# A change to a kernel

A Trainium2 kernel in raw Bass. Each change is traced through the code before it is run; then its result is given, and at the end why.

## The inputs

From the reference program:

~~~python
kernel_name = 'mk_flamingo_gated_d1_seqx_r4_47a221'
~~~

The reference program's inputs, by name, type and shape:

~~~text
x: float32 [8, 512, 256]
ctx_1024: float32 [8, 512, 256]
mask_Bx1x1xS2_ff0: float32 [8, 1, 1, 512]
g_xattn: float32 [1]
g_ffn: float32 [1]
L0_xattn_cq_w: float32 [256, 256]
L0_xattn_cq_b: float32 [256]
L0_xattn_ck_w: float32 [256, 256]
L0_xattn_ck_b: float32 [256]
L0_xattn_cv_w: float32 [256, 256]
L0_xattn_cv_b: float32 [256]
L0_xattn_co_w: float32 [256, 256]
L0_xattn_co_b: float32 [256]
L0_xattn_co_g: float32 [256]
L0_xattn_co_be: float32 [256]
L0_xattn_sq_w: float32 [256, 256]
L0_xattn_sq_b: float32 [256]
L0_xattn_sk_w: float32 [256, 256]
L0_xattn_sk_b: float32 [256]
L0_xattn_sv_w: float32 [256, 256]
L0_xattn_sv_b: float32 [256]
L0_xattn_so_w: float32 [256, 256]
L0_xattn_so_b: float32 [256]
L0_xattn_so_g: float32 [256]
L0_xattn_so_be: float32 [256]
L0_xattn_fi_w: float32 [256, 1024]
L0_xattn_fi_b: float32 [1024]
L0_xattn_fo_w: float32 [1024, 256]
L0_xattn_fo_b: float32 [256]
L0_xattn_fo_g: float32 [256]
L0_xattn_fo_be: float32 [256]
L0_ffn_rms_weight: float32 [256]
L0_ffn_gate_w: float32 [8, 256]
L0_ffn_w1: float32 [8, 896, 256]
L0_ffn_w2: float32 [8, 256, 896]
L0_ffn_w3: float32 [8, 896, 256]
~~~

## The kernel

This version passes the check below. Parts that the changes do not touch are left out, as marked.

~~~python
import concourse.bass as bass
from concourse import mybir
from contextlib import ExitStack
F32 = mybir.dt.float32
F32R = mybir.dt.float32r
BF16 = mybir.dt.bfloat16
U32 = mybir.dt.uint32
I32 = mybir.dt.int32
ALU = mybir.AluOpType
ACT = mybir.ActivationFunctionType
AX = mybir.AxisListType
P = 128
B, S, D = 8, 512, 256
H, DH = 16, 16
F = 1024
I = 896
NE = 8
QT = S // P
KD = D // P
KF = F // P
NP_ = H // 2
G = 4
NG = H // G
# ... lines 24 to 29 left out
GR = GT * P
T = B * S
STEPS = (2 * T + NE * (GR - 1)) // GR
STEPS += STEPS % 2
# ... lines 34 to 40 stand in the diff
BLOCK = 64
# ... lines 42 to 59 stand in the diff
    name = name.strip("<>")
    return name[:-1] if name[-1].isdigit() else name
def present(name, before, after, after2):
    if name.startswith("<"):
        return bool(before)
    if name.startswith(">>"):
        if not after2:
            return False
        return after2[0] or kind_of(name) not in ("ctx", "norm")
# ... lines 69 to 91 left out
def positive(count):
    return not isinstance(count, int) or count > 0
def split_products(hi_l, lo_l, hi_r, lo_r):
    return [(hi_l, hi_r), (hi_l, lo_r), (lo_l, hi_r)]
def attention_phase(nc, ctx, A, scratch):
    sb = lambda name, shape, dt=F32: ctx.enter_context(nc.sbuf_tensor(name, shape, dt))
    sem = lambda name: ctx.enter_context(nc.semaphore(name))
    ident = A["ident"]
# ... lines 100 to 103 left out
    col_of = lambda l, what, mt: cols[:, 6 * l + 2 * what + mt:6 * l + 2 * what + mt + 1]
    K, V, O = 1, 2, 3
    neg_half = sb("neg_half", [P, QT])
# ... lines 107 to 113 stand in the diff
            nc.sbuf_tensor("mask_hi", [B + 1, S], F32R) as mask_hi, \
            nc.sbuf_tensor("mask_lo", [B + 1, S], F32R) as mask_lo, \
            nc.psum_tensor("folded", [P, 2, D], F32) as folded, \
            nc.semaphore("weights_in") as weights_in, nc.semaphore("hi_made") as hi_made, \
            nc.semaphore("cleared") as cleared, nc.semaphore("spread") as spread, \
            nc.semaphore("fold_mm") as fold_mm, nc.semaphore("mask_raw_in") as mask_raw_in, \
            nc.semaphore("mask_hi_made") as mask_hi_made, \
            nc.semaphore("mask_lo_made") as mask_lo_made, \
            nc.semaphore("mask_zero") as mask_zero, nc.semaphore("ones_made") as ones_made, \
            nc.semaphore("mask_kept") as mask_kept, nc.Block() as block:
        @block.sync
        def _(sp):
# ... lines 126 to 132 left out
            sp.dma_start(scratch["masks"][0], mask_hi[:, :].bitcast(F32)).then_inc(mask_kept, 16)
            sp.wait_ge(mask_lo_made, 1)
            sp.dma_start(scratch["masks"][1], mask_lo[:, :].bitcast(F32)).then_inc(mask_kept, 16)
            sp.wait_ge(weights_in, 16 * (2 + len(ATTN_ROWS)))
            sp.wait_ge(mask_kept, 32)
        @block.vector
# ... lines 139 to 145 stand in the diff
            for row in (32, 96):
                dve.memset(qst[row:row + 32, :, :, :].bitcast(F32), 1.0)
            dve.wait_ge(mask_raw_in, 16)
            dve.tensor_scalar(mask_hi[:, :], mask_raw[:, :], 1 / SCALE, None, ALU.mult) \
# ... lines 150 to 155 left out
            for l in range(2):
                for k in range(KD):
                    dve.tensor_copy(v_bias[:, KD * l + k], col_of(l, 2, k).to_broadcast([P, P])) \
                        .then_inc(spread, 1)
# ... lines 160 to 169 left out
        def _(pe):
            pe.wait_ge(spread, 2 * KD)
            for l in range(2):
                for k in range(KD):
                    ins = pe.matmul(folded[:, l], v_bias[:, KD * l + k], w_raw[:, 4 * l + O, k],
                                    start=k == 0, stop=k == KD - 1)
            ins.then_inc(fold_mm, 1)
        @block.gpsimd
        def _(pool):
            pool.memset(kst[32:64, :, :, :].bitcast(F32), 1.0).then_inc(ones_made, 1)
            pool.wait_ge(ones_made, 1)
            pool.memset(kst[96:128, :, :, :].bitcast(F32), 1.0).then_inc(ones_made, 1)
            pool.wait_ge(ones_made, 2)
            for j in range(1, 8, 2):
                pool.wait_ge(hi_made, j + 1)
                pool.tensor_tensor(w_lo[:, j], w_raw[:, j], w_hi[:, j].bitcast(F32), ALU.subtract)
    parts = sb("parts", [P, 2, 2, S], F32R)
    staged = sb("staged", [P, STAGES, S])
    probs = A["spare"]
    a_hi = sb("a_hi", [P, KD, S], F32R)
    a_lo = sb("a_lo", [P, KD, S], F32R)
    ctx_hi = sb("ctx_hi", [P, KD, S], F32R)
# ... lines 192 to 204 stand in the diff
    var_eps = sb("var_eps", [P, 2, QT])
    rstd = sb("rstd", [P, 2, QT])
    settled = sb("settled", [P, 1])
    rden = sb("rden", [P, QT, G])
    ps = ctx.enter_context(nc.psum_tensor("ps", [P, 8, S], F32))
    SCORE, MAXIMA, OUT, MISC = 0, SCORE_BANKS, SCORE_BANKS + MAX_BANKS, SCORE_BANKS + MAX_BANKS + 1
    x_in, ctx_in, mask_in = sem("x_in"), sem("ctx_in"), sem("mask_in")
    x_stats, x_aggr, x_var, x_root, x_normed = (sem("x_" + n) for n in LN_STEPS)
    tr_ctx, ctx_up, ctx_hi_made, ctx_lo_made = (
        sem(n) for n in ("tr_ctx", "ctx_up", "ctx_hi_made", "ctx_lo_made"))
    tr_in, in_up, in_hi_made, in_lo_made = (
        sem(n) for n in ("tr_in", "in_up", "in_hi_made", "in_lo_made"))
    qk_mm, qk_up, qk_hi_made, qk_lo_made = (
        sem(n) for n in ("qk_mm", "qk_up", "qk_hi_made", "qk_lo_made"))
    tb_mm, tb_up, c_hi_made, c_lo_made = (
        sem(n) for n in ("tb_mm", "tb_up", "c_hi_made", "c_lo_made"))
# ... lines 221 to 228 stand in the diff
                                          ("ev_made", "at_tr", "rden_made", "at_norm"))
    o_mm, sum_made = sem("o_mm"), sem("sum_made")
    res_made, gain_made, shift_made, stored = (
        sem(n) for n in ("res_made", "gain_made", "shift_made", "stored"))
    t_stats, t_aggr, t_var, t_root, t_normed = (sem("t_" + n) for n in LN_STEPS)
# ... lines 234 to 258 left out
    def max_bank(m, par):
        return MAXIMA + (m + par * 64) % MAX_BANKS
# ... lines 261 to 265 left out
    def max_place(m):
        return m // 16, m // 8 % 2, m // 2 % 4, m % 2
    with nc.Block() as block:
# ... lines 269 to 280 stand in the diff
                    sp.wait_ge(tr_ctx, b * KD)
                sp.dma_start(ctx_tok[:, :, :], A["ctx"][b]).then_inc(ctx_in, 16)
            def load_mask(u, par, cross, b):
# ... lines 284 to 288 left out
                src = scratch["masks"][:, which:which + 1, :] if isinstance(which, int) \
                    else scratch["masks"][:, bass.ds(which, 1), :]
                for half in range(2):
                    row = BLOCK * half + MASK_ROW
                    sp.dma_start(kst[row:row + 2, par, :, :].bitcast(F32),
                                 src.to_broadcast([2, NP_, S])).then_inc(mask_in, 16)
# ... lines 295 to 300 left out
            def load_stack(u, par, kq, mt):
# ... lines 302 to 304 left out
                for slot, part in enumerate(STACKED[kq]):
                    src = scratch["parts"][kq, mt, part].rearrange("(a h d) n -> h d a n", a=4, h=2)
                    for half in range(2):
                        row = BLOCK * half + DH * slot
# ... lines 309 to 324 stand in the diff
                    .then_inc(stored, 16)
            def start(now, after):
# ... lines 327 to 332 stand in the diff
                    for kq in range(2):
# ... lines 334 to 367 stand in the diff
                sp.dma_start(A["fo_raw"], A["fo_w"]).then_inc(A["gelu_weights_in"], 16)
                store(u, *now)
            run(sp, start, period, end)
            sp.wait_ge(stored, 16 * 2 * B)
        @block.gpsimd
        def _(pool):
            def spread_row(name):
                return rows[name][:, :].unsqueeze(1).to_broadcast([P, QT, D])
            def root(n, var, done, count):
                pool.wait_ge(var, count)
                pool.tensor_tensor(rstd[:, n], var_eps[:, n], neg_half[:, :], ALU.pow) \
                    .then_inc(done, 1)
                pool.wait_ge(done, count)
            def split(hi, lo, stage, up, hi_made, lo_made, count):
                pool.wait_ge(up, count)
                pool.tensor_copy(hi, staged[:, stage]).then_inc(hi_made, 1)
                pool.wait_ge(hi_made, count)
                pool.tensor_tensor(lo, staged[:, stage], hi.bitcast(F32), ALU.subtract) \
                    .then_inc(lo_made, 1)
            def item(name, stage, u, cross, b):
# ... lines 388 to 404 left out
                          qk_lo_made, u * 4 + 2 * n + what + 1)
                elif kind == "tb":
                    if positive(2 * u):
# ... lines 408 to 439 stand in the diff
                        pool.tensor_scalar(sum_tok[:, qt], sum_tok[:, qt], mv[:, 1, qt, 0:1],
                                           rstd[:, 1, qt:qt + 1], ALU.subtract, ALU.mult) \
                            .then_inc(t_normed, 1)
                    pool.wait_ge(t_normed, u * QT + QT)
                    pool.tensor_tensor(sum_tok[:, :, :], sum_tok[:, :, :],
                                       spread_row("co_g" if cross else "so_g"), ALU.mult) \
                        .then_inc(gain_made, 1)
                    pool.wait_ge(gain_made, u + 1)
                    pool.tensor_tensor(sum_tok[:, :, :], sum_tok[:, :, :],
                                       spread_row("co_be" if cross else "so_be"), ALU.add) \
# ... lines 450 to 457 stand in the diff
                        item(name, places.get(name), 0, *now)
            def period(u, par, now, before, after, after2):
                places = {name: stage for slot in period_banks(before, after, after2)
                          for name, _, stage in slot}
                for name in POOL_ITEMS:
                    if present(name, before, after, after2):
# ... lines 464 to 481 left out
        def _(act):
            held = {}
            def up(ready, done, count, bank, stage, name, u, b, bias=None):
                act.wait_ge(ready, count)
# ... lines 486 to 488 left out
                if bias is None:
                    act.activation(staged[:, stage], ps[:, bank], ACT.Copy).then_inc(done, 1)
# ... lines 491 to 493 left out
            def item(name, bank, stage, u, cross, b, par):
# ... lines 495 to 502 left out
                elif kind in ("k", "q"):
                    what = "kq".index(kind)
                    up(qk_mm, qk_up, u * 4 + 2 * n + what + 1, bank, stage, name, u, b,
                       col_of(0 if cross else 1, what, n))
                elif kind == "v":
                    act.wait_ge(v_mm, u * 2 + n + 1)
# ... lines 509 to 519 stand in the diff
                    if name[0] == ">":
                        item(name[1:], bank, stage, 1, *after, 1)
                    else:
                        item(name, bank, stage, 0, *now, 0)
            def outputs(u, g):
                act.wait_ge(pv_mm, u * (NG * QT) + QT * g + QT)
                act.activation(ev[:, :], ps[:, OUT], ACT.Copy).then_inc(ev_made, 1)
# ... lines 527 to 531 left out
            def period(u, par, now, before, after, after2):
                banks = period_banks(before, after, after2)
                last = [(in_lo_made, (u + 2) * KD)] if after else []
                held.update({n: list(last) for n in range(STAGES)})
                late = []
                for s in range(SLOTS):
                    for half in range(2):
                        e = 2 * s + half
                        act.wait_ge(score_mm, u * 64 + e + 1)
                        if positive(u * (NG * QT) + (e - 8) // 4 + 1):
                            act.wait_ge(pv_mm, u * (NG * QT) + (e - 8) // 4 + 1)
                        act.activation(probs[:, e % 8], ps[:, score_bank(e, par)], ACT.Exp,
                                       scale=SCALE).then_inc(exp_made, 1)
                        if half == 0:
# ... lines 546 to 549 left out
                            late = []
                    if s % 8 == 1 and (s > 8 or before):
                        outputs(u if s > 8 else u - 1, (s // 8 - 1) % NG)
                    late = banks[s]
# ... lines 554 to 559 left out
        def _(dve):
            def item(name, bank, u, cross, b, par):
                kind, n = kind_of(name), int(name[-1])
                bank += MISC
                if kind == "at":
                    dve.wait_ge(at_tr, u * NG + n + 1)
                    src = ps[:, bank].rearrange("p (q j d) -> p q j d", q=QT, j=G)
                    if positive(u * NG + n):
                        dve.wait_ge(at_norm, u * NG + n)
                    dve.reciprocal(rden[:, :, :], src[:, :, :, DH]).then_inc(rden_made, 1)
                    dve.wait_ge(rden_made, u * NG + n + 1)
                    dve.tensor_tensor(
# ... lines 572 to 574 left out
                        ALU.mult).then_inc(at_norm, 1)
                elif kind == "o":
                    dve.wait_ge(o_mm, u * 2 + n + 1)
                    if n == 0:
                        dve.wait_ge(res_made, u + 1)
                        if positive(u):
# ... lines 581 to 590 stand in the diff
                    dve.bn_aggr(mv[:, n, qt], stats[:, n, qt]).then_inc(s_aggr, 1)
# ... lines 592 to 605 stand in the diff
                    dve.wait_ge(nz_made, u * NG + g - 1)
# ... lines 607 to 622 stand in the diff
                for s in range(SLOTS):
                    for name, bank, _ in late:
                        item(name.strip("<>"), bank, *whose(name, u, now, before, after, after2),
                             1 - par if name[0] in "<>" else par)
                    late = [n for n in banks[s] if kind_of(n[0]) in ("at", "o")]
                    for m in (2 * s + LEAD, 2 * s + LEAD + 1):
                        if m < 64:
# ... lines 630 to 639 stand in the diff
            taken = {n: [] for n in range(MISC_BANKS)}
            def frees(name, u, b):
                kind, n = kind_of(name), int(name[-1])
                return {"ctx": lambda: (ctx_up, b * KD + n + 1),
                        "in": lambda: (in_up, u * KD + n + 1),
                        "tb": lambda: (tb_up, u * KD + n + 1),
# ... lines 646 to 652 stand in the diff
                for qt in range(QT):
                    ins = pe.transpose(ps[:, bank, qt * P:(qt + 1) * P],
                                       src[:, qt, mt * P:(mt + 1) * P], ident[:, :])
                return ins
            def product(out, left, right):
                terms = [t for ls, rs in zip(left, right) for t in split_products(*ls, *rs)]
                for n, (l_, r_) in enumerate(terms):
                    ins = pe.matmul(out, l_, r_, start=n == 0, stop=n == len(terms) - 1)
                return ins
            def item(name, place, u, cross, b):
                for s, count in taken[place]:
                    pe.wait_ge(s, count)
# ... lines 665 to 669 left out
                key_side = (ctx_hi, ctx_lo) if cross else (a_hi, a_lo)
                if kind == "ctx":
                    pe.wait_ge(ctx_in, b * 16 + 16)
                    turn(bank, ctx_tok, n).then_inc(tr_ctx, 1)
                elif kind == "in":
                    if cross:
# ... lines 676 to 682 stand in the diff
                        pe.wait_ge(in_lo_made, u * KD + KD)
                        if cross:
                            pe.wait_ge(ctx_lo_made, b * KD + KD)
# ... lines 686 to 688 left out
                elif kind == "v":
                    for t in range(2):
                        c = slice((2 * n + t) * P, (2 * n + t + 1) * P)
                        ins = product(ps[:, bank, t * D:(t + 1) * D],
# ... lines 693 to 704 stand in the diff
                        ins = pe.transpose(ps[:, bank, qt * P:(qt + 1) * P],
                                           ev[:, qt * P:(qt + 1) * P], ident[:, :])
                    ins.then_inc(at_tr, 1)
                elif kind == "tb":
                    pe.wait_ge(at_norm, u * NG + 2 * n + 2)
                    turn(bank, at_tok, 0).then_inc(tb_mm, 1)
                elif kind == "o":
                    if n == 0:
                        pe.wait_ge(c_lo_made, u * KD + KD)
                    for t in range(2):
                        c = slice((2 * n + t) * P, (2 * n + t + 1) * P)
                        ins = product(ps[:, bank, t * D:(t + 1) * D],
                                      [(c_hi[:, k, c], c_lo[:, k, c]) for k in range(KD)],
                                      [w(O, k, slice(0, D)) for k in range(KD)])
                    ins.then_inc(o_mm, 1)
            def maximum(u, m, par):
                g, i, qt, half = max_place(m)
                pair = 2 * g + i
# ... lines 723 to 725 left out
                    if m == 0:
                        pe.wait_ge(mask_in, 32 * u + 32)
                before = last_in_bank(m, par, MAX_BANKS)
# ... lines 729 to 736 stand in the diff
                before = last_in_bank(e, par, SCORE_BANKS)
                if positive(u * 64 + before + 1):
                    pe.wait_ge(exp_made, u * 64 + before + 1)
                block = slice(BLOCK * half, BLOCK * half + SCORE_ROWS)
                pe.matmul(ps[:, score_bank(e, par)], kst[block, par, pair, kt * P:(kt + 1) * P],
                          qst[block, par, pair, :], start=True, stop=True).then_inc(score_mm, 1)
            def values(u, g, kt, par):
                pe.wait_ge(exp_made, u * 64 + 16 * g + 4 * kt + 4)
                if kt == 0:
                    if positive(u * NG + g):
                        pe.wait_ge(ev_made, u * NG + g)
                    if g == 0:
                        pe.wait_ge(v_made, u * 2 + 2)
                for j in range(G):
                    ins = pe.matmul(ps[32 * j:32 * j + 32, OUT], vaug[:, par, kt, G * g + j],
                                    probs[:, (4 * kt + j) % 8], start=kt == 0, stop=kt == QT - 1,
                                    tile_position=(0, 32 * j))
                ins.then_inc(pv_mm, 1)
            def start(now, after):
                for name, place, _ in start_banks():
                    if name[0] == ">":
                        item(name[1:], place, 1, *after)
                    else:
                        item(name, place, 0, *now)
                    for m in START_MAXIMA.get(name, ()):
                        maximum(0, m, 0)
            def end(u, now):
                values(u, NG - 1, QT - 1, u % 2)
# ... lines 765 to 775 stand in the diff
                    g, kt, i = s // 8, s // 2 % 4, s % 2
                    if s % 8 == 0:
                        pe.wait_ge(nm_in, 64 * (u * NG + g + 1))
                    for half in range(2):
                        score(u, 2 * s + half, par)
                    for m in (2 * s + LEAD, 2 * s + LEAD + 1):
# ... lines 782 to 793 left out
def gelu_phase(nc, ctx, A, scratch):
    sb = lambda name, shape, dt=F32: ctx.enter_context(nc.sbuf_tensor(name, shape, dt))
    sem = lambda name: ctx.enter_context(nc.semaphore(name))
    ident, topv, slots, tanh_g = A["ident"], A["topv"], A["slots"], A["tanh_g"]
# ... lines 798 to 807 left out
    before = sb("before", [P, P], BF16)
# ... lines 809 to 811 left out
    with nc.sbuf_tensor("gate_raw", [P, KD, NE], F32) as gate_raw, \
            nc.sbuf_tensor("g_raw", [P, 2], F32) as g_raw, \
            nc.semaphore("weights_in") as weights_in, \
            nc.semaphore("hi_made") as hi_made, \
            nc.semaphore("lo_made") as lo_made, \
            nc.semaphore("ones_made") as ones_made, \
            nc.semaphore("iota_made") as iota_made, \
            nc.semaphore("tanh_made") as tanh_made, \
# ... lines 820 to 859 left out
    resid = sb("g_resid", [P, 2, QT, D])
    x_tok = sb("gx_tok", [P, 2, QT, D])
# ... lines 862 to 871 left out
    stats = sb("g_stats", [P, 3, QT, 6])
    mv = sb("g_mv", [P, 3, QT, 2])
    var_eps = sb("g_var_eps", [P, 3, QT])
    rstd = sb("g_rstd", [P, 3, QT])
# ... lines 876 to 883 left out
    place = sb("place", [P, QT, NE])
# ... lines 885 to 888 left out
    ps = ctx.enter_context(nc.psum_tensor("ps_g", [P, 8, S], F32))
    FI, FO, MISC = 0, 2, 6
    BANK = {"hn0": 6, "hn1": 7, "lg": 6, "in0": 7, "rank": 6, "in1": 7}
    x2_in, x_in = [sem("x2_in0"), sem("x2_in1")], [sem("gx_in0"), sem("gx_in1")]
    tr_in, a_hi_made, a_lo_made = sem("g_tr_in"), sem("a_hi_made"), sem("a_lo_made")
    res_made = sem("g_res_made")
# ... lines 895 to 897 left out
    sum_made = sem("g_sum_made")
    s_stats, s_aggr, s_var, s_root, s_normed = (sem("s_" + n) for n in LN_STEPS)
# ... lines 900 to 905 left out
    stored = sem("g_stored")
# ... lines 907 to 923 left out
    with nc.Block() as block:
# ... lines 925 to 945 left out
        def _(pool):
# ... lines 947 to 950 left out
            def row(name):
# ... lines 952 to 1021 left out
        def _(dve):
# ... lines 1023 to 1031 left out
            def moments(n, src, in_stats, in_aggr, count):
                for qt in range(QT):
                    dve.bn_stats(stats[:, n, qt], src[:, qt]).then_inc(in_stats, 1)
                dve.wait_ge(in_stats, count * QT)
                dve.tensor_copy(settled[:, :], stats[:, n, 0, 0:1])
                for qt in range(QT):
                    dve.bn_aggr(mv[:, n, qt], stats[:, n, qt]).then_inc(in_aggr, 1)
                dve.wait_ge(in_aggr, count * QT)
# ... lines 1040 to 1191 left out
            def turn(bank, src, mt):
                for qt in range(QT):
                    ins = pe.transpose(ps[:, bank, qt * P:(qt + 1) * P],
                                       src[:, qt, mt * P:(mt + 1) * P], ident[:, :])
                return ins
# ... lines 1197 to 1269 left out
def expert_phase(nc, ctx, A, scratch):
    sb = lambda name, shape, dt=F32: ctx.enter_context(nc.sbuf_tensor(name, shape, dt))
    sem = lambda name: ctx.enter_context(nc.semaphore(name))
    ident, experts, running = A["ident"], A["experts"], A["running"]
# ... lines 1274 to 1278 left out
    ps = ctx.enter_context(nc.psum_tensor("ps_e", [P, 8, 512], F32))
    with nc.sbuf_tensor("steps_f", [P, STEPS], F32) as steps_f, \
# ... lines 1281 to 1297 left out
        def _(dve):
# ... lines 1299 to 1323 left out
            expert, begun, spare, inside, row = (found[:, m] for m in range(5))
# ... lines 1325 to 1372 left out
    x_in = [sem("x_in0"), sem("x_in1")]
# ... lines 1374 to 1394 left out
    with nc.Block() as block:
# ... lines 1396 to 1500 left out
        def _(pe):
            def turn_rows(i, n, k, mt):
# ... lines 1503 to 1506 left out
                for t in range(GT):
                    ins = pe.transpose(ps[:, 7, t * P:(t + 1) * P],
                                       x_raw[:, k, t, mt * P:(mt + 1) * P], ident[:, :])
                ins.then_inc(xt_mm, 1)
            def up(n, k, it):
# ... lines 1512 to 1514 left out
                for c in range(2):
# ... lines 1516 to 1521 left out
                    for m, (left, right) in enumerate(terms):
                        ins = pe.matmul(ps[:, 2 * slot + c, 0:GR], left, right, start=m == 0,
                                        stop=m == len(terms) - 1)
                    ins.then_inc(up_mm, 1)
            def down(n, k, it):
# ... lines 1527 to 1532 left out
                for t in range(GT):
# ... lines 1534 to 1536 left out
                    for m, (left, right) in enumerate(terms):
                        ins = pe.matmul(ps[:, 4 + t, 0:D], left, right, start=it == 0 and m == 0,
# ... lines 1539 to 1557 left out
def combine_phase(nc, ctx, A, scratch, out):
    sb = lambda name, shape, dt=F32: ctx.enter_context(nc.sbuf_tensor(name, shape, dt))
    sem = lambda name: ctx.enter_context(nc.semaphore(name))
# ... lines 1561 to 1567 left out
    gap_made, exp_made, share_made, sum_made, out_sent = (
        sem(n) for n in ("gap_made", "share_exp", "share_made", "sum_made", "out_sent"))
    with nc.Block() as block:
# ... lines 1571 to 1598 left out
        def _(dve):
# ... lines 1600 to 1611 left out
            for b in range(B):
# ... lines 1613 to 1615 left out
                for s in range(2):
                    if s:
                        dve.wait_ge(sum_made, QT * (2 * b + 1))
                    for qt in range(QT):
                        n = QT * b + qt
                        dve.scalar_tensor_tensor(res[:, k, qt], picked[:, k, s, qt],
                                                 share[:, 2 + s, n:n + 1], res[:, k, qt],
                                                 ALU.mult, ALU.add).then_inc(sum_made, 1)
def build(nc, A, out):
    with ExitStack() as ctx:
        sb = lambda name, shape, dt=F32: ctx.enter_context(nc.sbuf_tensor(name, shape, dt))
        A["ident"] = sb("ident", [P, P])
# ... lines 1628 to 1630 left out
        A["gelu_weights_in"] = ctx.enter_context(nc.semaphore("gelu_weights_in"))
# ... lines 1632 to 1638 left out
        xs = nc.dram_tensor("xs", [NE * CAP, D], F32).ap()
        eo = nc.dram_tensor("eo", [STEPS * GR, D], F32).ap()
        res = nc.dram_tensor("res", [B, P, QT, D], F32).ap()
# ... lines 1642 to 1650 stand in the diff
                ident = A["ident"]
                pool.memset(ident[:, :], 0.0).then_inc(ident_zero, 1)
                pool.wait_ge(ident_zero, 1)
                pool.affine_select(out=ident[:, :], in_=ident[:, :], compare_op=ALU.not_equal,
# ... lines 1655 to 1663 left out
def kernel(**inputs):
# ... lines 1665 to 1668 left out
    arrays, A = {}, {}
    def give(name, a):
        a = np.ascontiguousarray(a)
        arrays["in_" + name] = a
        A[name] = nc.dram_tensor("in_" + name, a.shape, mybir.dt.from_np(a.dtype),
# ... lines 1674 to 1701 left out
~~~

## The check

Each version is built for the chip and then run in the instruction-level simulator with its race detector on. The run must end, and the outputs must be finite and agree with the reference within bounds. A version can fail by a data race, a semaphore race, a deadlock, NaN or inf, wrong values, a read of memory that it has not written, or a refusal by the build. The simulator fills memory that was never written with NaN and refuses most reads of bytes that still belong to an earlier tile.

## Change 1, to the kernel above

~~~diff
--- before.py
+++ after.py
@@ -34,7 +34,7 @@
 CAP = T + GR
 SCORE_BANKS, MAX_BANKS, MISC_BANKS = 3, 2, 2
 SLOTS = NG * 2 * QT
-LEAD = 28
+LEAD = 36
 ATTN_ROWS = ["co_b", "co_g", "co_be", "so_b", "so_g", "so_be"]
 GELU_ROWS = ["fo_b", "fo_g", "fo_be", "rms"]
 LN_STEPS = ("stats", "aggr", "var", "root", "normed")
@@ -42,18 +42,17 @@
 MASK_ROW, MAX_ROW = 3 * DH, 3 * DH + 2
 MAX_ROWS, SCORE_ROWS = MASK_ROW + 2, MAX_ROW + 2
 STACKED = ((0, 1, 0), (0, 0, 1))
-PERIOD_ITEMS = {2: [">k0"], 3: ["<at3"], 4: ["nm1"], 5: [">q0"], 6: ["<tb1"], 8: ["<o0"],
-                10: ["<o1"], 11: ["at0"], 12: ["nm2"], 13: [">k1"], 15: [">q1"], 17: [">v0"],
-                19: ["at1"], 20: ["nm3"], 21: [">v1"], 22: ["tb0"], 24: [">>ctx0"],
-                25: [">>ctx1"], 27: ["at2"], 28: [">nm0"], 29: [">>in0"], 30: [">>in1"]}
+PERIOD_ITEMS = {0: [">k0"], 2: [">q0"], 4: ["<at3"], 6: ["<tb1"], 8: [">k1"], 10: [">q1"],
+                12: ["<o0"], 14: ["<o1"], 16: ["at0", ">>ctx0"], 18: [">v0"], 20: ["at1", ">>ctx1"],
+                22: ["tb0", ">>in0"], 24: [">v1"], 26: [">>in1"], 28: ["at2"]}
 START_ITEMS = ["ctx0", "ctx1", "in0", "in1", "k0", "q0", "k1", "q1", "v0", "v1", ">ctx0", ">ctx1",
-               ">in0", ">in1", "nm0"]
-START_MAXIMA = {">ctx1": range(0, 16), ">in1": range(16, 20), "nm0": range(20, LEAD)}
+               ">in0", ">in1"]
+START_MAXIMA = {">ctx1": range(0, 16), ">in1": range(16, LEAD)}
 END_ITEMS = ["at3", "tb1", "o0", "o1"]
 STAGED = ("ctx", "in", "k", "q", "tb")
-POOL_ITEMS = ["nz1", ">k0", ">q0", "<tb1", "nz2", ">resid", "<finish", "nz3", ">k1", ">q1",
-              ">>norm", "tb0", ">nz0", ">>ctx0", ">>ctx1", ">>in0", ">>in1"]
-STAGES = 3
+POOL_ITEMS = [">k0", ">q0", ">>norm", "<tb1", ">k1", ">q1", ">>ctx0", "<finish", ">>ctx1", "tb0",
+              ">>in0", ">>in1", ">>resid"]
+STAGES, KEPT = 3, 4
 POOL_LO, DVE_LO = (2, 3, 4, 5), (0, 1, 6, 7)
 ROUTE_STEPS = 24
 def kind_of(name):
@@ -107,7 +106,8 @@
     kst = sb("kst", [P, 2, NP_, S], F32R)
     qst = sb("qst", [P, 2, NP_, S], F32R)
     vaug = sb("vaug", [P, 2, QT, H, 2 * DH])
-    nz = sb("nz", [P, 2, QT, 32])
+    nz = sb("nz", [P, QT * 32])
+    nzt = sb("nzt", [P, 2, QT * 32])
     with nc.sbuf_tensor("w_raw", [P, 8, KD, D], F32) as w_raw, \
             nc.sbuf_tensor("v_bias", [P, 2 * KD, P], F32) as v_bias, \
             nc.sbuf_tensor("mask_raw", [B + 1, S], F32) as mask_raw, \
@@ -139,7 +139,7 @@
         def _(dve):
             dve.memset(mask_raw[:, :], 0.0).then_inc(mask_zero, 1)
             dve.memset(neg_half[:, :], -0.5)
-            dve.memset(nz[:, :, :, :], 0.0)
+            dve.memset(nz[:, :], 0.0)
             dve.memset(vaug[:, :, :, :, :], 0.0).then_inc(cleared, 1)
             dve.wait_ge(cleared, 1)
             dve.memset(vaug[:, :, :, :, DH:DH + 1], 1.0)
@@ -192,13 +192,11 @@
     ctx_lo = sb("ctx_lo", [P, KD, S], F32R)
     c_hi = sb("c_hi", [P, KD, S], F32R)
     c_lo = sb("c_lo", [P, KD, S], F32R)
-    x_tok = sb("x_tok", [P, QT, D])
+    x_tok = sb("x_tok", [P, KEPT, QT, D])
     ctx_tok = sb("ctx_tok", [P, QT, D])
-    resid = sb("resid", [P, 2, QT, D])
     at_tok = sb("at_tok", [P, QT, P])
     sum_tok = sb("sum_tok", [P, QT, D])
     ev = sb("ev", [P, S])
-    nm = sb("nm", [8, 2, S], F32R)
     nraw = sb("nraw", [P, 2, QT, 2, 2])
     stats = sb("stats", [P, 2, QT, 6])
     mv = sb("mv", [P, 2, QT, 2])
@@ -221,8 +219,8 @@
     k_out, q_out, k_in, q_in = (sem(n) for n in ("k_out", "q_out", "k_in", "q_in"))
     v_mm, v_made = sem("v_mm"), sem("v_made")
     max_mm, max_made = sem("max_mm"), sem("max_made")
-    nz_hi_made, nz_made, nm_tr, nm_up, nm_in = (
-        sem(n) for n in ("nz_hi_made", "nz_made", "nm_tr", "nm_up", "nm_in"))
+    nz_hi_made, nz_made, nz_turned, nm_out, nm_in = (
+        sem(n) for n in ("nz_hi_made", "nz_made", "nz_turned", "nm_out", "nm_in"))
     score_mm, exp_made = sem("score_mm"), sem("exp_made")
     pv_mm = sem("pv_mm")
     ev_made, at_tr, rden_made, at_norm = (sem(n) for n in
@@ -269,12 +267,11 @@
         @block.sync
         def _(sp):
             def load_x(u, cross, b):
-                if positive(u):
-                    sp.wait_ge(res_made, u)
-                    sp.wait_ge(tr_in, u * KD)
+                if u >= KEPT:
+                    sp.wait_ge(sum_made, 2 * (u - KEPT + 1))
                 if not cross:
-                    sp.wait_ge(stored, 16 * (u - 2))
-                sp.dma_start(x_tok[:, :, :], A["x"][b] if cross else scratch["x1"][b]) \
+                    sp.wait_ge(stored, 16 * ((b if b < 3 else 2 * b - 2) + 1))
+                sp.dma_start(x_tok[:, u % KEPT], A["x"][b] if cross else scratch["x1"][b]) \
                     .then_inc(x_in, 16)
             def load_ctx(b):
                 if positive(b * KD):
@@ -309,16 +306,23 @@
                         sp.dma_start(
                             (kst, qst)[kq][row:row + DH, par, 4 * mt:4 * mt + 4, :].bitcast(F32),
                             src[half]).then_inc((k_in, q_in)[kq], 16)
+            def keep_maxima(u, g):
+                sp.wait_ge(nz_turned, u * NG + g + 1)
+                if positive(u * NG + g - 1):
+                    sp.wait_ge(nm_in, 64 * (u * NG + g - 1))
+                sp.dma_start(scratch["maxima"][g % 2], nzt[:, g % 2, :]).then_inc(nm_out, 16)
             def load_maxima(u, par, g):
-                sp.wait_ge(nm_up, u * NG + g + 1)
+                sp.wait_ge(nm_out, 16 * (u * NG + g + 1))
                 if positive(u * NG + g):
                     sp.wait_ge(nm_in, 64 * (u * NG + g))
+                src = scratch["maxima"][g % 2].rearrange("(b z h i t) n -> z h i t b n", b=4, z=4,
+                                                              h=2, i=2)[0]
                 for half in range(2):
                     row = BLOCK * half + MAX_ROW
                     for i in range(2):
-                        r = 4 * half + 2 * i
-                        sp.dma_start(qst[row:row + 2, par, 2 * g + i, :].bitcast(F32),
-                                     nm[r:r + 2, g % 2, :].bitcast(F32)).then_inc(nm_in, 16)
+                        sp.dma_start(qst[row:row + 2, par, 2 * g + i, :]
+                                     .rearrange("p (b n) -> p b n", b=4).bitcast(F32),
+                                     src[half, i]).then_inc(nm_in, 16)
             def store(u, cross, b):
                 sp.wait_ge(shift_made, u + 1)
                 sp.dma_start(scratch["x1" if cross else "x2"][b], sum_tok[:, :, :]) \
@@ -327,6 +331,7 @@
                 load_x(0, *now)
                 load_ctx(0)
                 load_mask(0, 0, *now)
+                load_x(1, *after)
                 for mt in range(2):
                     for kq in range(2):
                         keep_parts(0, kq, mt)
@@ -334,34 +339,43 @@
                         load_stack(0, 0, kq, mt)
                     if mt == 0:
                         load_ctx(1)
-                        load_x(1, *after)
-                load_maxima(0, 0, 0)
+                for g in range(2):
+                    keep_maxima(0, g)
+                    load_maxima(0, 0, g)
             def period(u, par, now, before, after, after2):
-                if after2 and after2[0]:
-                    load_ctx(after2[1])
+                late = after2 and not after2[0] and before and before[1] == after2[1]
+                if after2:
+                    if after2[0]:
+                        load_ctx(after2[1])
+                    if not late:
+                        load_x(u + 2, *after2)
                 if after:
                     load_mask(u + 1, 1 - par, *after)
                     keep_parts(u + 1, 0, 0)
-                load_maxima(u, par, 1)
-                if after:
                     keep_parts(u + 1, 1, 0)
                     load_stack(u + 1, 1 - par, 0, 0)
+                keep_maxima(u, 2)
+                if after:
                     load_stack(u + 1, 1 - par, 1, 0)
-                if after2 and after2[0]:
-                    load_x(u + 2, *after2)
                 load_maxima(u, par, 2)
                 if after:
                     keep_parts(u + 1, 0, 1)
                     keep_parts(u + 1, 1, 1)
                     load_stack(u + 1, 1 - par, 0, 1)
+                keep_maxima(u, 3)
+                if after:
                     load_stack(u + 1, 1 - par, 1, 1)
+                load_maxima(u, par, 3)
+                if after:
+                    keep_maxima(u + 1, 0)
                 if before:
                     store(u - 1, *before)
-                load_maxima(u, par, 3)
-                if after2 and not after2[0]:
+                if late:
                     load_x(u + 2, *after2)
                 if after:
                     load_maxima(u + 1, 1 - par, 0)
+                    keep_maxima(u + 1, 1)
+                    load_maxima(u + 1, 1 - par, 1)
             def end(u, now):
                 sp.wait_ge(pv_mm, 2 * B * NG * QT)
                 sp.dma_start(A["fi_raw"], A["fi_w"]).then_inc(A["gelu_weights_in"], 16)
@@ -408,32 +422,17 @@
                         pool.wait_ge(o_mm, 2 * u)
                     split(c_hi[:, n], c_lo[:, n], stage, tb_up, c_hi_made, c_lo_made,
                           u * KD + n + 1)
-                elif kind == "nz":
-                    pool.wait_ge(max_made, u * 64 + 16 * n + 16)
-                    if positive(u * NG + n - 1):
-                        pool.wait_ge(nm_tr, u * NG + n - 1)
-                    place = nz[:, n % 2, :, 0:8].rearrange("p q (h i t) -> p q h i t", h=2, i=2)
-                    pool.tensor_copy(place[:, :, :, :, 0].bitcast(F32R), nraw[:, n % 2]) \
-                        .then_inc(nz_hi_made, 1)
-                    pool.wait_ge(nz_hi_made, u * NG + n + 1)
-                    pool.tensor_tensor(place[:, :, :, :, 1].bitcast(F32R), nraw[:, n % 2],
-                                       place[:, :, :, :, 0], ALU.subtract).then_inc(nz_made, 1)
                 elif kind == "norm":
                     root(0, x_var, x_root, b + 1)
                     for qt in range(QT):
-                        pool.tensor_scalar(x_tok[:, qt], x_tok[:, qt], mv[:, 0, qt, 0:1],
-                                           rstd[:, 0, qt:qt + 1], ALU.subtract, ALU.mult) \
-                            .then_inc(x_normed, 1)
+                        x = x_tok[:, u % KEPT, qt]
+                        pool.tensor_scalar(x, x, mv[:, 0, qt, 0:1], rstd[:, 0, qt:qt + 1],
+                                           ALU.subtract, ALU.mult).then_inc(x_normed, 1)
                 elif kind == "resid":
-                    if cross:
-                        pool.wait_ge(x_normed, b * QT + QT)
-                    else:
-                        pool.wait_ge(x_in, u * 16 + 16)
-                    if positive(u * 2 - 2):
-                        pool.wait_ge(sum_made, u * 2 - 2)
-                    pool.tensor_tensor(
-                        resid[:, u % 2], x_tok[:, :, :],
-                        spread_row("co_b" if cross else "so_b"), ALU.add).then_inc(res_made, 1)
+                    pool.wait_ge(tr_in, u * KD + KD)
+                    x = x_tok[:, u % KEPT]
+                    pool.tensor_tensor(x, x, spread_row("co_b" if cross else "so_b"), ALU.add) \
+                        .then_inc(res_made, 1)
                 elif kind == "finish":
                     root(1, t_var, t_root, u + 1)
                     for qt in range(QT):
@@ -450,8 +449,8 @@
                         .then_inc(shift_made, 1)
             def start(now, after):
                 places = {name: stage for name, _, stage in start_banks()}
-                for name in ("norm", "resid", "ctx0", "ctx1", "in0", "in1", "k0", "q0", ">norm",
-                             "k1", "q1", ">ctx0", ">ctx1", "nz0", ">in0", ">in1"):
+                for name in ("norm", "ctx0", "ctx1", "in0", "in1", "k0", "q0", "k1", "q1", ">norm",
+                             "resid", ">ctx0", ">ctx1", ">in0", ">in1", ">resid"):
                     if name[0] == ">":
                         item(name.strip(">"), places.get(name), 1, *after)
                     else:
@@ -509,11 +508,6 @@
                     act.activation(vaug[:, par, 2 * n:2 * n + 2, :, 0:DH],
                                    ps[:, bank].rearrange("p (t h d) -> p t h d", t=2, d=DH),
                                    ACT.Copy).then_inc(v_made, 1)
-                elif kind == "nm":
-                    act.wait_ge(nm_tr, u * NG + n + 1)
-                    if positive(u * NG + n - 1):
-                        act.wait_ge(nm_in, 64 * (u * NG + n - 1))
-                    act.activation(nm[0:8, n % 2], ps[0:8, bank], ACT.Copy).then_inc(nm_up, 1)
             def start(now, after):
                 held.update({n: [] for n in range(STAGES)})
                 for name, bank, stage in start_banks():
@@ -581,10 +575,11 @@
                             dve.wait_ge(stored, u * 16)
                     dve.tensor_tensor(sum_tok[:, 2 * n:2 * n + 2],
                                       ps[:, bank].rearrange("p (t d) -> p t d", t=2),
-                                      resid[:, par, 2 * n:2 * n + 2], ALU.add).then_inc(sum_made, 1)
-            def moments(n, src, s_stats, s_aggr, s_var, count):
-                for qt in range(QT):
-                    dve.bn_stats(stats[:, n, qt], src[:, qt]).then_inc(s_stats, 1)
+                                      x_tok[:, u % KEPT, 2 * n:2 * n + 2], ALU.add) \
+                        .then_inc(sum_made, 1)
+            def spread(n, src, s_stats, qt):
+                dve.bn_stats(stats[:, n, qt], src[:, qt]).then_inc(s_stats, 1)
+            def gather(n, s_stats, s_aggr, s_var, count):
                 dve.wait_ge(s_stats, count * QT + QT)
                 dve.tensor_copy(settled[:, :], stats[:, n, 0, 0:1])
                 for qt in range(QT):
@@ -592,14 +587,28 @@
                 dve.wait_ge(s_aggr, count * QT + QT)
                 dve.tensor_scalar(var_eps[:, n], mv[:, n, :, 1], LN_EPS, None, ALU.add) \
                     .then_inc(s_var, 1)
-            def x_moments(u, b):
-                dve.wait_ge(x_in, u * 16 + 16)
-                if positive(b):
-                    dve.wait_ge(x_normed, b * QT)
-                moments(0, x_tok, x_stats, x_aggr, x_var, b)
-            def sum_moments(u):
-                dve.wait_ge(sum_made, u * 2 + 2)
-                moments(1, sum_tok, t_stats, t_aggr, t_var, u)
+            def x_moments(step, u, b):
+                if step == 0:
+                    dve.wait_ge(x_in, u * 16 + 16)
+                    if positive(b):
+                        dve.wait_ge(x_aggr, b * QT)
+                if step < QT:
+                    spread(0, x_tok[:, u % KEPT], x_stats, step)
+                else:
+                    if positive(b):
+                        dve.wait_ge(x_normed, b * QT)
+                    gather(0, x_stats, x_aggr, x_var, b)
+            def sum_moments(step, u):
+                if step == 0:
+                    dve.wait_ge(sum_made, u * 2 + 2)
+                    if u:
+                        dve.wait_ge(t_aggr, u * QT)
+                if step < QT:
+                    spread(1, sum_tok, t_stats, step)
+                else:
+                    if u:
+                        dve.wait_ge(t_normed, u * QT)
+                    gather(1, t_stats, t_aggr, t_var, u)
             def reduce_max(u, m, par):
                 g, i, qt, half = max_place(m)
                 if m % 16 == 0 and positive(u * NG + g - 1):
@@ -607,16 +616,37 @@
                 dve.wait_ge(max_mm, u * 64 + m + 1)
                 dve.tensor_reduce(nraw[:, g % 2, qt, half, i:i + 1], ps[:, max_bank(m, par)], AX.X,
                                   ALU.max, negate=True).then_inc(max_made, 1)
+                if m % 16 == 15:
+                    turn_max(u, g)
+            def turn_max(u, g):
+                n = u * NG + g
+                dve.wait_ge(max_made, u * 64 + 16 * g + 16)
+                if n:
+                    dve.wait_ge(nz_turned, n)
+                place = nz[:, :].rearrange("p (q w) -> p q w", w=32)[:, :, 0:8] \
+                    .rearrange("p q (h i t) -> p q h i t", h=2, i=2)
+                dve.tensor_copy(place[:, :, :, :, 0].bitcast(F32R), nraw[:, g % 2]) \
+                    .then_inc(nz_hi_made, 1)
+                dve.wait_ge(nz_hi_made, n + 1)
+                dve.tensor_tensor(place[:, :, :, :, 1].bitcast(F32R), nraw[:, g % 2],
+                                  place[:, :, :, :, 0], ALU.subtract).then_inc(nz_made, 1)
+                dve.wait_ge(nz_made, n + 1)
+                if n > 1:
+                    dve.wait_ge(nm_out, 16 * (n - 1))
+                dve.transpose(nzt[:, g % 2, :].rearrange("p (r q) -> p q r", q=QT),
+                              nz[:, :].rearrange("p (q w) -> p q w", q=QT)).then_inc(nz_turned, 1)
             def start(now, after):
-                x_moments(0, 0)
-                x_moments(1, 1)
+                for b in range(2):
+                    for step in range(QT + 1):
+                        x_moments(step, b, b)
                 for m in range(LEAD):
                     reduce_max(0, m, 0)
             def end(u, now):
                 for name, bank, _ in end_banks():
                     if kind_of(name) in ("at", "o"):
                         item(name, bank, u, *now, u % 2)
-                sum_moments(u)
+                for step in range(QT + 1):
+                    sum_moments(step, u)
             def period(u, par, now, before, after, after2):
                 banks = period_banks(before, after, after2)
                 late = []
@@ -630,10 +660,10 @@
                             reduce_max(u, m, par)
                         elif after:
                             reduce_max(u + 1, m - 64, 1 - par)
-                    if before and s == 12:
-                        sum_moments(u - 1)
-                    if after2 and after2[0] and s == 18:
-                        x_moments(u + 2, after2[1])
+                    if before and 16 <= s <= 16 + QT:
+                        sum_moments(s - 16, u - 1)
+                    if after2 and after2[0] and 4 <= s <= 4 + QT:
+                        x_moments(s - 4, u + 2, after2[1])
             run(dve, start, period, end)
         @block.tensor
         def _(pe):
@@ -646,7 +676,6 @@
                         "k": lambda: (qk_up, u * 4 + 2 * n + 1),
                         "q": lambda: (qk_up, u * 4 + 2 * n + 2),
                         "v": lambda: (v_made, u * 2 + n + 1),
-                        "nm": lambda: (nm_up, u * NG + n + 1),
                         "at": lambda: (at_norm, u * NG + n + 1),
                         "o": lambda: (sum_made, u * 2 + n + 1)}[kind]()
             def turn(bank, src, mt):
@@ -676,7 +705,7 @@
                         pe.wait_ge(x_normed, b * QT + QT)
                     else:
                         pe.wait_ge(x_in, u * 16 + 16)
-                    turn(bank, x_tok, n).then_inc(tr_in, 1)
+                    turn(bank, x_tok[:, u % KEPT], n).then_inc(tr_in, 1)
                 elif kind in ("k", "q"):
                     side = key_side if kind == "k" else (a_hi, a_lo)
                     if n == 0:
@@ -693,12 +722,6 @@
                                       [(key_side[0][:, k, c], key_side[1][:, k, c]) for k in range(KD)],
                                       [w(V, k, slice(0, D)) for k in range(KD)])
                     ins.then_inc(v_mm, 1)
-                elif kind == "nm":
-                    pe.wait_ge(nz_made, u * NG + n + 1)
-                    for qt in range(QT):
-                        ins = pe.matmul(ps[0:32, bank, qt * P:(qt + 1) * P], nz[:, n % 2, qt],
-                                        ident[:, :], start=True, stop=True, tile_position=(0, 0))
-                    ins.then_inc(nm_tr, 1)
                 elif kind == "at":
                     pe.wait_ge(ev_made, u * NG + n + 1)
                     for qt in range(QT):
@@ -729,8 +752,9 @@
                 if positive(u * 64 + before + 1):
                     pe.wait_ge(max_made, u * 64 + before + 1)
                 block = slice(BLOCK * half, BLOCK * half + MAX_ROWS)
-                pe.matmul(ps[:, max_bank(m, par)], qst[block, par, pair, qt * P:(qt + 1) * P],
-                          kst[block, par, pair, :], start=True, stop=True).then_inc(max_mm, 1)
+                queries = qst[block, par, pair, :].rearrange("p (n q) -> p q n", q=QT)
+                pe.matmul(ps[:, max_bank(m, par)], queries[:, qt], kst[block, par, pair, :],
+                          start=True, stop=True).then_inc(max_mm, 1)
             def score(u, e, par):
                 g, kt, i, half = e // 16, e // 4 % 4, e // 2 % 2, e % 2
                 pair = 2 * g + i
@@ -765,11 +789,9 @@
                 for name, place, _ in end_banks():
                     item(name, place, u, *now)
             def period(u, par, now, before, after, after2):
-                last = [(nm_up, u * NG + 1)]
+                last = [(at_norm, u * NG - 1)] if before else []
                 if after:
                     last.append((in_up, (u + 2) * KD))
-                else:
-                    last.append((at_norm, u * NG - 1))
                 taken.update({n: list(last) for n in range(MISC_BANKS)})
                 banks = period_banks(before, after, after2)
                 for s in range(SLOTS):
@@ -1642,9 +1664,10 @@
         x2 = nc.dram_tensor("x2", [B, P, QT, D], F32).ap()
         x1 = nc.dram_tensor("x1", [B, P, QT, D], F32).ap()
         parts = nc.dram_tensor("parts_kept", [2, KD, 2, P, S], F32).ap()
+        maxima = nc.dram_tensor("maxima", [2, P, QT * 32], F32).ap()
         masks = nc.dram_tensor("masks", [2, B + 1, S], F32).ap()
         scratch = {"x1": x1, "x2": x2, "xs": xs, "eo": eo, "res": res, "parts": parts,
-                   "masks": masks}
+                   "masks": masks, "maxima": maxima}
         with nc.semaphore("ident_zero") as ident_zero, nc.Block() as block:
             @block.gpsimd
             def _(pool):
~~~

### Trace

1. Hunks in order.
   - `LEAD` goes from 28 to 36. The `PERIOD_ITEMS`, `START_*` and `POOL_ITEMS` schedules are rewritten, the `nm`/`nz` items vanish, and `KEPT = 4` appears.
   - `nz` becomes [P,128] and `nzt` [P,2,128] is new.
   - `x_tok` gets four slots; `resid` and `nm` are gone.
   - Semaphores `nz_turned` and `nm_out` replace `nm_tr` and `nm_up`.
   - `load_x` has new waits (`sum_made`, `stored`) and slot `u % KEPT`. `keep_maxima`/`load_maxima` go through DRAM `maxima`.
   - SP start/period order changes: `load_x(1)` moves up, and a `late` case is added.
   - Pool: `nz` item removed; `norm` and `resid` work in place in `x_tok`.
   - ScalarE and PE lose `nm`. VectorE gains `turn_max` and stepwise moments.
   - PE: query columns are taken with stride 4, and the `taken` seeds change.
   - DRAM `maxima` [2,P,128] is added.

2. Layout of the maxima. The transpose gives `nzt[32b+w, r*4+q] = nz[32b+r, q*32+w]`. DRAM rows split as (b 4)(z 4)(h 2)(i 2)(t 2) = 128, and z = 0 selects w < 8. The destination column is b*128 + r*4 + q = 4*(32b+r) + q. `queries[:, qt]` takes columns 4n+qt, so partition n of the maximum is query 4n+qt. The two agree, and scores use natural column order. The DRAM side does the partition regrouping, while the SBUF destination keeps partitions in dim 0. Values close here.

3. Buffers of the maxima. With n = 4u+g, `turn_max` waits for `max_made` of 16 more, `nz_turned >= n` before rewriting `nz`, `nz_made >= n+1` before the transpose, and `nm_out >= 16*(n-1)` before reusing the `nzt` slot of n-2. For n = 2 that is 16, which is keep 0 complete. `keep_maxima` waits `nm_in >= 64*(n-1)`, so load n-2 has finished reading its DRAM slot. `load_maxima` waits `nm_out >= 16*(n+1)` before it reads.

4. Counting of `nm_in` and `nm_out`. One load is 4 DMAs, 64 in all. Before load n the SP queue waits `nm_in >= 64*n`, so no two groups are in flight together. Keep n+1 follows load n, which has waited for keep n. Every threshold therefore has one meaning.

5. Could SP deadlock in a period? `keep_maxima(u,2)` needs m = 47, which is s = 5. `keep_maxima(u,3)` needs m = 63, s = 13. `keep_maxima(u+1,0)` needs m = 79, s = 21, and `keep_maxima(u+1,1)` needs m = 95, s = 29. Next-unit maxima begin at 2s+36 = 64, s = 14, with `>k0` and `>q0` at 0 and 2 and their stacks loaded after keep 2. The mt = 1 stacks are first needed at m = 32 of the next unit, s = 30, after `>k1` and `>q1` at 8 and 10. At start, 36 maxima turn groups 0 and 1, exactly what SP start keeps. No cycle appears in the printed waits.

6. `x_tok` slots. Loading u reuses the slot of u-4 and waits `sum_made >= 2*(u-3)`: for u = 4 that is 2, both halves of unit 0. In period 2 unit 0 is already summed. The Pool add waits `tr_in` u*2+2, so both PE reads are past, and `o` waits `res_made >= u+1`. In-place norm follows `x_var`, after the statistics reads. Those accesses close.

7. The `stored` wait. The formula places cross b at u = b for b < 3 and 2b-2 after. That implies cross 0,1,2, self 0 at 3, cross 3 at 4, up to cross 7 at 12 and self 7 at 15; `run` itself is left out. Self 0 loads in period 1 with `late` true, after `store(0)`, needing 16. Self 1 loads in period 3, needing 32, with `store(1)` issued in period 2. Self 7 in period 13 is late, after `store(12)`, needing 208. No deadlock, and the late load precedes PE's `>>in0` at slot 22: its predecessor `keep_maxima(u+1,0)` needs only slot 21.

8. Counting of `x_in`. Readers use `dve.wait_ge(x_in, u * 16 + 16)` and `pe.wait_ge(x_in, u * 16 + 16)`. Each load adds 16. Can two loads be in flight at once? The old `load_x(1)` waited `res_made >= 1` and `tr_in >= 2`, both after unit 0 had been read, so load 0 was complete. Now `if u >= KEPT` is false for u = 1, and cross skips the `stored` wait.
   SP start now issues `load_x(0, *now)`, `load_ctx(0)`, `load_mask(0, 0, *now)`, `load_x(1, *after)`. `load_ctx(0)` has `positive(0)` false, so no wait. Some lines of `load_mask` are left out, but its printed task is the mask rows, and nothing printed makes SP wait on `x_in` or on a consumer of `x_tok`.

9. Consequence of step 8. VectorE's `x_moments(0, 0, 0)` waits `x_in >= 16` while 32 increments may be on their way. The Trainium skill's DMA page says completion is not FIFO per issuing engine, and that two DMAs in flight on one semaphore let the wait pass with part of the first still missing: for example 8 from each. The wait can be met by different increments, and `bn_stats` of `x_tok[:, 0, 0]` is then not ordered after its DMA.

10. Does the same arise later? `load_x(u+2)` opens period u. Before it, SP ended period u-1 with `keep_maxima(u,1)`, needing m = 95 at slot 29, and PE issued that after `>>in1` of u+1 at slot 26, whose `x_in` or `x_normed` wait covers load u+1. The late case has the same cover. For unit 2, period 0 opens after `load_maxima(0,0,1)`, whose m = 31 comes after `>in1` on PE. Only the start pair is exposed.

11. Statistics. `spread` waits `x_aggr >= b*QT` before rewriting `stats`; `gather` waits `x_normed >= b*QT` before rewriting `mv`. `sum_moments` does the same with `t_aggr` and `t_normed`, and `sum_tok` is complete after `o1`, handled at slot 15 before step 16. These close.

12. PE `taken` seeds. For u with `before`, `at_norm >= 4u-1` covers `at2`, and `in_up >= 2*(u+2)` covers `>>in1`. In the last period only `at_norm` remains, with `>v1` of slot 24 as the other recent bank user. `values` waits `v_made` at g = 0 and should precede slot 4, though its slot lines are left out. No fault is established.

13. Space and legality. `x_tok` adds 12 KiB, `resid` frees 8, `nm` frees 4, and `nz`/`nzt` add half a KiB. The sum is small. VectorE's 32x32 transpose works SBUF to SBUF on whole blocks. Whether the builder takes the 3-D views rests on unseen code.

14. Weighing. Layout, slots and deadlock close. The open fault is the pair of starting loads on `x_in`, present on every run and met at VectorE's first wait on `x_in`. It is a semaphore race first, with the data race following from it. The residual doubt is the omitted part of `load_mask` and how strictly the detector treats one queue. The forecast is a semaphore race.

Verdict before the run: it fails with a semaphore race (chance of passing: 27 in 100).

### Result

The version failed with a semaphore race.

~~~text
SemaphoreRace: DVE (I-6249) waits for semaphore $113 x_in >= 16, which can be met by SP (I-165) (incremented it to 16) and also by SP (I-169) (incremented it to 32): on hardware the wait may pass after either.
~~~

## Trying a fix

Steps 8 and 9 found it: SP I-165 and I-169 are the loads of units 0 and 1, and DVE I-6249 is the wait `x_in >= 16` either can meet. SP must wait for earlier loads before issuing the next; inside `load_x` that covers every unit.

~~~diff
--- before.py
+++ after.py
@@ -268,4 +268,6 @@
         def _(sp):
             def load_x(u, cross, b):
+                if positive(u):
+                    sp.wait_ge(x_in, 16 * u)
                 if u >= KEPT:
                     sp.wait_ge(sum_made, 2 * (u - KEPT + 1))
~~~

The load of unit u now starts only once `x_in` holds 16 * u, so its increments follow all those that a wait for unit u - 1 counts. The new wait depends only on DMAs already issued and cannot close a cycle, and the four slots and the new order stay. The risk is a second fault behind this one, likely in the left-out waits of the stack loads or the new bank schedule; the printed counts of `nm_out`, `nm_in` and `stored` close. Chance of passing: 77 in 100.

The patched version passed the check.

The run confirms that the wait `x_in >= 16` can no longer be met by a later load, and none of the faults that the forecast feared behind the left-out lines showed; the patched version was not run on a chip. The patch cures the fault. It gives up the overlap of the two starting `x_tok` loads. By step 10 a wait before `load_x(1, *after)` in the start block should also do; no run tested that.

## Why change 1 failed

The deciding rule is in the message and on the Trainium skill's DMA page: with two DMAs in flight together on one semaphore, a count of 16 can be made of parts of both. In the passing kernel `sp.wait_ge(res_made, u)` and `sp.wait_ge(tr_in, u * KD)` held the second load until unit 0 had been read. A chip could run `bn_stats` on rows not yet landed; not run there.

The trace in hindsight. Steps 8 and 9 decided it. One detail of step 5 is false: it puts both mt = 0 stacks after keep 2, but the diff has `load_stack(u + 1, 1 - par, 0, 0)` before `keep_maxima(u, 2)`, and only the query stack follows it. The verdict does not rest on this detail. The result settles the doubt of step 14 about how strictly one queue is treated, and the left-out lines of `load_mask` held nothing that ordered the loads.

Step 10's view that later loads are covered is not contradicted, but not tested alone either: the failing run stopped earlier, and the patched version guards every load with u above 0. Step 7 took the order of units from the `stored` formula, as `run` is left out. Step 12 left PE's bank seeds and step 13 the builder's view of the 3-D patterns open; the patched version keeps both unchanged and passes in the simulator.

To carry over. When a buffer gains slots and its load drops the wait on the consumer, check whether that wait also kept two DMAs on one counting semaphore from being in flight together while some wait counts only the first of them, starting with the prologue loads.
